# A change to a kernel

A Trainium2 kernel in raw Bass. Each change is traced through the code before it is run; then its result is given, and at the end why.

## The inputs

From the reference program:

~~~python
kernel_name = 'mk_metaformer_d1_conv_nchw256_r4_0c400a'
_drawn_inputs = setup_inputs
def setup_inputs(seed: int=0):
    np.random.seed(seed)
    _w = jnp.asarray
    def _rec_inputs():
        import jax
        import jax.numpy as jnp
        _gk = jax.random.key(seed)
        x = -0.0003957 + 1 * jax.random.normal(jax.random.fold_in(_gk, 1), (16, 64, 56, 56), jnp.float32)
        return x
    x = _rec_inputs()
    def _L0_conv_setup():
        import jax, jax.numpy as jnp
        import numpy as np
        B, C, H, W = (16, 64, 56, 56)
        K = 7
        G = 16
        RR = 4
        CR = C // RR
        EPS = 1e-05
        key = jax.random.key(seed)
        ks = jax.random.split(key, 7)
        s1 = 1.0 / np.sqrt(C)
        s2 = 1.0 / np.sqrt(CR)
        return {'x': jax.random.normal(ks[0], (B, C, H, W), jnp.float32), 'w1': jax.random.uniform(ks[1], (CR, C), jnp.float32, -s1, s1), 'b1': jax.random.uniform(ks[2], (CR,), jnp.float32, -s1, s1), 'gamma': jnp.ones((CR,), jnp.float32), 'beta': jnp.zeros((CR,), jnp.float32), 'w2': jax.random.uniform(ks[3], (K * K * G, CR), jnp.float32, -s2, s2), 'b2': jax.random.uniform(ks[4], (K * K * G,), jnp.float32, -s2, s2)}
    _L0_conv_all = _L0_conv_setup()
    _L0_conv_in = {k: v for k, v in _L0_conv_all.items() if k in ('w1', 'b1', 'gamma', 'beta', 'w2', 'b2')}
    del _L0_conv_all
    def _L0_ffn_setup():
        import jax, jax.numpy as jnp
        import numpy as np
        TOP_K = 2
        key = jax.random.key(seed)
        ks = jax.random.split(key, 4)
        B, L, D, H, E = (8, 1024, 64, 256, 8)
        s = 0.02
        return {'x': jax.random.normal(ks[0], (B, L, D), jnp.float32), 'Wg': jax.random.normal(ks[1], (D, E), jnp.float32) * s, 'bg': jnp.zeros((E,), jnp.float32), 'W1': jax.random.normal(ks[2], (E, D, H), jnp.float32) * s, 'b1': jnp.zeros((E, H), jnp.float32), 'W2': jax.random.normal(ks[3], (E, H, D), jnp.float32) * s, 'b2': jnp.zeros((E, D), jnp.float32)}
    _L0_ffn_all = _L0_ffn_setup()
    _L0_ffn_in = {k: v for k, v in _L0_ffn_all.items() if k in ('Wg', 'bg', 'W1', 'b1', 'W2', 'b2')}
    del _L0_ffn_all
    return {'x': x, 'L0_conv_w1': _L0_conv_in['w1'], 'L0_conv_b1': _L0_conv_in['b1'], 'L0_conv_gamma': _L0_conv_in['gamma'], 'L0_conv_beta': _L0_conv_in['beta'], 'L0_conv_w2': _L0_conv_in['w2'], 'L0_conv_b2': _L0_conv_in['b2'], 'L0_ffn_Wg': _L0_ffn_in['Wg'], 'L0_ffn_bg': _L0_ffn_in['bg'], 'L0_ffn_W1': _L0_ffn_in['W1'], 'L0_ffn_b1': _L0_ffn_in['b1'], 'L0_ffn_W2': _L0_ffn_in['W2'], 'L0_ffn_b2': _L0_ffn_in['b2']}
def setup_inputs(seed=0):
    import zlib
    import numpy as np
    out = dict(_drawn_inputs(seed))
    spreads = {'L0_conv_gamma': (1.0, 0.2),
     'L0_conv_beta': (0.0, 0.1),
     'L0_ffn_bg': (0.0, 0.496),
     'L0_ffn_b1': (0.0, 0.8),
     'L0_ffn_b2': (0.0, 0.368)}
    factors = {'L0_conv_b1': 8.0, 'L0_ffn_Wg': 2.804, 'L0_ffn_W1': 8.0, 'L0_ffn_W2': 7.475}
    for name, (base, spread) in spreads.items():
        noise = np.random.default_rng([zlib.crc32(name.encode()), seed]).standard_normal(out[name].shape)
        drawn = base * np.exp(spread * noise) if base else spread * noise
        out[name] = jnp.asarray(drawn.astype(out[name].dtype))
    for name, factor in factors.items():
        out[name] = (out[name] * factor).astype(out[name].dtype)
    return out
~~~

## The kernel

This version passes the check below. Parts that the changes do not touch are left out, as marked.

~~~python
from contextlib import ExitStack
import concourse.bass as bass
from concourse import mybir
F32 = mybir.dt.float32
F32R = mybir.dt.float32r
I32 = mybir.dt.int32
U32 = mybir.dt.uint32
ALU = mybir.AluOpType
ACT = mybir.ActivationFunctionType
AX_X = mybir.AxisListType.X
P = 128
B, C, H, W = 16, 64, 56, 56
# ... lines 13 to 19 left out
E = 8
# ... lines 21 to 31 left out
TOKENS = B * HW
# ... lines 33 to 37 left out
BB = BATCH * GROUP
DUOS = E * (E - 1) // 2
TILE_BLOCKS = 3
TILE = TILE_BLOCKS * P
TILES = (TOKENS + DUOS * (TILE - 1)) // TILE
# ... lines 43 to 96 left out
class ExpertTables:
    def __init__(self, nc, kept):
        def sb(name, shape, dt=F32):
            return kept.enter_context(nc.sbuf_tensor("moe_" + name, shape, dt))
# ... lines 101 to 114 left out
        self.blank = sb("blank", [P, TILE_BLOCKS, ROW])
# ... lines 116 to 139 left out
def norm_stage(nc, x, conv_w1, conv_b1, gamma, beta, conv_w2, conv_b2, xs, rs, ones_rows, vf,
# ... lines 141 to 145 left out
    with ExitStack() as ctx:
        def sb(name, shape, dt=F32):
            return ctx.enter_context(nc.sbuf_tensor(name, shape, dt))
# ... lines 149 to 229 left out
        def _(sp):
            x_pairs = x.rearrange("(p i) c h w -> p (i c) (h w)", i=PARITY)
            def load(pair):
                if pair >= 2:
                    sp.wait_ge(x_in[pair % 2], pair // 2 * 16)
                sp.dma_start(xin[:, pair, :], x_pairs[pair]).then_inc(x_in[pair % 2], 16)
# ... lines 236 to 286 left out
        def _(pool):
# ... lines 288 to 372 left out
            pool.iota(tab.blank[:, :, ROW_ID:ROW_ID + 1].bitcast(I32), pattern=[[0, TILE_BLOCKS], [0, 1]],
# ... lines 374 to 377 left out
            for n in range(2):
# ... lines 379 to 385 left out
                pool.tensor_tensor(w1_lo[:, cols], w1_raw[:, :], w1_hi[:, cols].bitcast(F32),
                                   ALU.subtract).then_inc(w_lo, 1)
                pool.wait_ge(w_lo, n + 1)
        @block.scalar
        def _(act):
# ... lines 391 to 400 left out
            def center_and_square(it, k):
# ... lines 402 to 404 left out
                nc.scalar.activation(cen[k % 4][:, :, :], cen_ps[k % 2][:, :, 0:T],
                                     ACT.Copy).then_inc(cen_out, 1)
# ... lines 407 to 443 left out
        def _(pe):
            pe.wait_ge(shaped, 2)
            pe.wait_ge(cleared, CLEARED)
            def center_unit(it, k):
# ... lines 448 to 451 left out
                pair = xin[:, bass.ds(it * 2 + k % 2, 1), :].rearrange("p u n -> p (u n)")
                for t in range(2):
                    at = (2 * (k // 2) + t) * T
                    mm = nc.tensor.matmul(cen_ps[k % 2][:, t, 0:T], center[:, :],
                                          pair[:, at:at + T], start=True, stop=True)
# ... lines 457 to 511 left out
        def _(dve):
# ... lines 513 to 563 left out
            nc.vector.tensor_tensor(chan[:, 2:3], chan[:, 1:2], chan[:, 4:5], ALU.subtract).then_inc(bn_own, 1)
# ... lines 565 to 575 left out
            nc.vector.tensor_tensor(ab[0:CR, 1:2], gb[:, 1:2], chan[:, 5:6], ALU.subtract).then_inc(bn_own, 1)
# ... lines 577 to 579 left out
def conv_stage(nc, xs, rs, ones_rows, vf, co, affine, pick):
# ... lines 581 to 586 left out
    with ExitStack() as ctx:
        def sb(name, shape, dt=F32):
            return ctx.enter_context(nc.sbuf_tensor(name, shape, dt))
# ... lines 590 to 686 left out
        def _(pool):
            def step(it, k):
                if k % PARITY == 0:
# ... lines 690 to 692 left out
                    pool.tensor_tensor(band_lo[slot][:, :], band[slot][:, :],
                                       band_hi[slot][:, :].bitcast(F32), ALU.subtract).then_inc(b_lo, 1)
                for r in range(STRIPS):
# ... lines 696 to 698 left out
                    pool.tensor_tensor(xq_lo[slot][rows, 0:XP], xq[slot][rows, 0:XP],
                                       xq_hi[slot][rows, 0:XP].bitcast(F32), ALU.subtract).then_inc(x_lo_pool, 1)
            rounds(pool, STEPS, PER, 0, step)
        @block.scalar
        def _(act):
            def split_band(it, k):
# ... lines 705 to 707 left out
                nc.scalar.activation(band_hi[slot][:, :], band[slot][:, :], ACT.Copy).then_inc(b_hi, 1)
            def split_maps(it, k, r):
# ... lines 710 to 715 left out
                nc.scalar.activation(xq_hi[slot][rows, :], xq[slot][rows, :], ACT.Copy).then_inc(x_hi, 1)
            def evacuate(it, k, s):
# ... lines 718 to 720 left out
                nc.scalar.activation(ob[s][:, :], o_ps[s][:, 0:CN], ACT.Copy).then_inc(ob_done, 1)
# ... lines 722 to 791 left out
        def _(dve):
            def low_part(it, k, r):
# ... lines 794 to 796 left out
                nc.vector.tensor_tensor(xq_lo[slot][rows, XP:XN], xq[slot][rows, XP:XN],
                                        xq_hi[slot][rows, XP:XN].bitcast(F32), ALU.subtract).then_inc(x_lo_dve, 1)
# ... lines 799 to 825 left out
def gate_stage(nc, x, co, tables, ident, centered, gates, token_rows, tile_table):
    XC, PSB, SQ = 3, 4, 2
    tab = tables
    with ExitStack() as ctx:
        def sb(name, shape, dt=F32):
            return ctx.enter_context(nc.sbuf_tensor("gate_" + name, shape, dt))
# ... lines 832 to 849 left out
        upper = sb("upper", [P, BB])
        lower = sb("lower", [P, BB])
# ... lines 852 to 914 left out
        def _(sp):
# ... lines 916 to 933 left out
            for d in range(DUOS):
                row = sp.value_load(tail_i[0:1, d:d + 1], min_val=0, max_val=SPARE - TILE)
# ... lines 936 to 951 left out
        def _(act):
            def unit(n):
                act.wait_ge(unit_done, n + 1)
                now = u_ps[n % PSB][:, 0:GROUP * GATE_COLS].rearrange("p (j c) -> p j c", c=GATE_COLS)[:, :, 0:C]
                nc.scalar.activation(centered[:, n, :, :], now, ACT.Copy).then_inc(cen_out, 1)
# ... lines 957 to 1011 left out
        def _(dve):
# ... lines 1013 to 1028 left out
            def batch(b):
# ... lines 1030 to 1060 left out
                nc.vector.tensor_tensor(gap[:, :], top2[:, :], top1[:, :], ALU.subtract).then_inc(gap_done, 1)
# ... lines 1062 to 1067 left out
                nc.vector.tensor_tensor(upper[:, :], best1[:, :], best2[:, :], ALU.max).then_inc(own, 1)
                nc.vector.tensor_tensor(lower[:, :], best1[:, :], best2[:, :], ALU.min).then_inc(own, 1)
                nc.vector.tensor_tensor(side[:, :], best1[:, :], best2[:, :], ALU.is_gt).then_inc(own, 1)
                dve.wait_ge(own, base + 16)
                nc.vector.tensor_scalar(less2[:, :], upper[:, :], -2.0, None, ALU.add).then_inc(own, 1)
                dve.wait_ge(own, base + 17)
                nc.vector.scalar_tensor_tensor(tri[:, :], upper[:, :], -1.0, less2[:, :],
                                               ALU.add, ALU.mult).then_inc(own, 1)
                dve.wait_ge(own, base + 18)
                nc.vector.scalar_tensor_tensor(duo[:, :], tri[:, :], 0.5, lower[:, :],
# ... lines 1078 to 1083 left out
                for part, op in ((slice(0, HALF_DUOS), ALU.add), (slice(HALF_DUOS, DUOS), ALU.subtract)):
# ... lines 1085 to 1114 left out
                nc.vector.tensor_tensor(upto[:, :, :], upto[:, :, :],
                                        start[:, :].unsqueeze(2).broadcast_to([P, DUOS, BB]), ALU.add).then_inc(own, 1)
                dve.wait_ge(own, base + 32)
                nc.vector.tensor_tensor(upto[:, :, :], upto[:, :, :], hot[:, :, :], ALU.mult).then_inc(own, 1)
                dve.wait_ge(own, base + 33)
                nc.vector.tensor_reduce(place[:, :], upto[:, :, :].rearrange("p d j -> p j d"), AX_X,
                                        ALU.add).then_inc(own, 1)
                dve.wait_ge(own, base + 34)
                nc.vector.tensor_copy(index[b % 2][:, :], place[:, :]).then_inc(placed, 1)
            dve.wait_ge(set_up, 3)
            for b in range(BATCHES):
                for k in range(BATCH):
                    unit(b * BATCH + k)
                batch(b)
            nc.vector.tensor_scalar(signed[:, 0:HALF_DUOS], running[:, 0:HALF_DUOS], 1.0, None,
                                    ALU.add).then_inc(tab_own, 1)
            nc.vector.tensor_scalar(signed[:, HALF_DUOS:], running[:, HALF_DUOS:], -1.0, None,
                                    ALU.add).then_inc(tab_own, 1)
            dve.wait_ge(tab_own, 2)
            nc.vector.tensor_tensor(tail[:, :], signed[:, :], tab.duo_at[:, 0:DUOS], ALU.add).then_inc(tab_own, 1)
            nc.vector.scalar_tensor_tensor(total[:, :], signed[:, :], -1.0, signed[:, :], ALU.mult,
                                           ALU.max).then_inc(tab_own, 1)
            dve.wait_ge(tab_own, 3)
            nc.vector.tensor_copy(tail_i[:, :], tail[:, :]).then_inc(tail_done, 1)
            dve.wait_ge(tab_own, 4)
            nc.vector.tensor_scalar(near[:, :], total[:, :], 1.0 / TILE, None, ALU.mult).then_inc(tab_own, 1)
            dve.wait_ge(tab_own, 5)
            nc.vector.tensor_copy(nearf[:, :], near[:, :]).then_inc(tab_own, 1)
            dve.wait_ge(tab_own, 6)
            nc.vector.scalar_tensor_tensor(short[:, :], nearf[:, :], float(TILE), total[:, :],
                                           ALU.mult, ALU.is_lt).then_inc(tab_own, 1)
            dve.wait_ge(tab_own, 7)
            nc.vector.tensor_tensor(tiles[:, :], nearf[:, :], short[:, :], ALU.add).then_inc(tab_own, 1)
            dve.wait_ge(tab_own, 8)
            nc.vector.tensor_tensor_scan(ends[:, :], tab.every_p[:, 0:DUOS], tiles[:, :], 0.0,
                                         ALU.mult, ALU.add).then_inc(tab_own, 1)
            dve.wait_ge(tab_own, 9)
            nc.vector.tensor_tensor(begin[:, :], ends[:, :], tiles[:, :], ALU.subtract).then_inc(tab_own, 1)
            nc.vector.tensor_tensor(passed[:, :, :], tab.tile_no[:, :].unsqueeze(2).broadcast_to([P, 2, DUOS]),
                                    ends[:, :].unsqueeze(1).broadcast_to([P, 2, DUOS]), ALU.is_ge).then_inc(tab_own, 1)
            dve.wait_ge(tab_own, 10)
            nc.vector.tensor_tensor(begin[:, :], begin[:, :], tab.duo_step[:, :], ALU.mult).then_inc(tab_own, 1)
            dve.wait_ge(tab_own, 12)
            nc.vector.tensor_tensor(offset[:, 0:DUOS], begin[:, :], tab.duo_at[:, 0:DUOS], ALU.add).then_inc(tab_own, 1)
            nc.vector.tensor_copy(offset[:, DUOS:], tab.duo_at[:, DUOS:]).then_inc(tab_own, 1)
            dve.wait_ge(tab_own, 14)
            nc.vector.tensor_tensor(skip[:, :], offset[:, 1:], offset[:, 0:DUOS], ALU.subtract).then_inc(tab_own, 1)
            nc.vector.tensor_reduce(duo_of[:, :], passed[:, :, :], AX_X, ALU.add).then_inc(tab_own, 1)
            dve.wait_ge(tab_own, 15)
            nc.vector.tensor_tensor(jumped[:, :, :], passed[:, :, :],
                                    skip[:, :].unsqueeze(1).broadcast_to([P, 2, DUOS]), ALU.mult).then_inc(tab_own, 1)
            dve.wait_ge(tab_own, 16)
            nc.vector.tensor_tensor(over[:, :, :], duo_of[:, :].unsqueeze(2).broadcast_to([P, 2, E - 2]),
                                    tab.steps[:, :].unsqueeze(1).broadcast_to([P, 2, E - 2]),
                                    ALU.is_ge).then_inc(tab_own, 1)
            nc.vector.tensor_scalar(down[:, :], duo_of[:, :], float(HALF_DUOS), -2.0, ALU.is_ge,
                                    ALU.mult).then_inc(tab_own, 1)
            nc.vector.tensor_scalar(spent[:, :], duo_of[:, :], float(DUOS), 1.0, ALU.is_ge,
                                    ALU.add).then_inc(tab_own, 1)
            dve.wait_ge(tab_own, 17)
            nc.vector.tensor_reduce(half[:, :], jumped[:, :, :], AX_X, ALU.add).then_inc(tab_own, 1)
            dve.wait_ge(tab_own, 20)
            nc.vector.tensor_tensor(down[:, :], down[:, :], spent[:, :], ALU.add).then_inc(tab_own, 1)
            nc.vector.tensor_reduce(more[:, :], over[:, :, :], AX_X, ALU.add).then_inc(tab_own, 1)
            dve.wait_ge(tab_own, 22)
            nc.vector.scalar_tensor_tensor(down[:, :], tab.tile_no[:, :], float(TILE), down[:, :],
                                           ALU.mult, ALU.mult).then_inc(tab_own, 1)
            dve.wait_ge(tab_own, 24)
            nc.vector.tensor_tensor(half[:, :], half[:, :], down[:, :], ALU.add).then_inc(tab_own, 1)
            nc.vector.tensor_scalar(table[:, :, 1], more[:, :], -1.0, float(E - 2), ALU.mult,
                                    ALU.add).then_inc(tab_own, 1)
            nc.vector.scalar_tensor_tensor(table[:, :, 3], more[:, :], 1.0, more[:, :], ALU.add,
                                           ALU.mult).then_inc(tab_own, 1)
            dve.wait_ge(tab_own, 25)
            nc.vector.tensor_scalar(table[:, :, 0], half[:, :], offset[:, 0:1], None, ALU.add).then_inc(tab_own, 1)
            dve.wait_ge(tab_own, 27)
            nc.vector.scalar_tensor_tensor(table[:, :, 2], table[:, :, 3], 0.5, duo_of[:, :], ALU.mult,
                                           ALU.subtract).then_inc(tab_own, 1)
            dve.wait_ge(tab_own, 29)
            nc.vector.tensor_scalar(table[:, :, 2], table[:, :, 2], float(E - 1), None, ALU.add).then_inc(tab_own, 1)
# ... lines 1195 to 1201 stand in the diff
        def sb(name, shape, dt=F32):
            return ctx.enter_context(nc.sbuf_tensor("exp_" + name, shape, dt))
        def ps(name, shape):
            return ctx.enter_context(nc.psum_tensor("exp_" + name, shape, F32))
        def sem(name):
            return ctx.enter_context(nc.semaphore("exp_" + name))
# ... lines 1208 to 1214 stand in the diff
        wy = sb("wy", [P, TILE_BLOCKS, 2, C])
        mix = [sb(f"mix{i}", [P, TILE_BLOCKS, C]) for i in range(3)]
        h_ps = [ps(f"h_ps{i}", [P, 512]) for i in range(HT)]
        x_ps = ps("x_ps", [P, 512])
        y_ps = [ps(f"y_ps{i}", [P, 512]) for i in range(2)]
        t_ps = ps("t_ps", [P, 512])
        spec_in = sem("spec_in")
        xt_in = [sem(f"xt_in{i}") for i in range(XT)]
        pack_in = [sem(f"pack_in{i}") for i in range(WT)]
        high = sem("high")
        low = sem("low")
        turned = sem("turned")
        tok_done = sem("tok_done")
        h_done = sem("h_done")
        gelu_done = sem("gelu_done")
        y_done = sem("y_done")
        first_out = sem("first_out")
        second_out = sem("second_out")
        back = sem("back")
        scaled = sem("scaled")
        mixed_done = sem("mixed_done")
        mix_out = [sem(f"mix_out{i}") for i in range(3)]
        block = ctx.enter_context(nc.Block())
        @block.sync
# ... lines 1239 to 1259 stand in the diff
                pool.wait_ge(mixed_done, t + 1)
                for j in range(TILE_BLOCKS):
                    pool.indirect_dma_start(
                        out=mixed[:, :],
                        out_offset=bass.IndirectOffsetOnAxis(
                            ap=xt[t % XT][:, j, ROW_ID:ROW_ID + 1].bitcast(U32), axis=0),
                        in_=mix[t % 3][:, j, :], in_offset=None,
                        bounds_check=TOKENS - 1, oob_is_err=False).then_inc(mix_out[t % 3], 16)
            for i in range(3):
                pool.wait_ge(mix_out[i], len(range(i, TILES, 3)) * TILE_BLOCKS * 16)
        @block.scalar
# ... lines 1271 to 1279 stand in the diff
                if t >= 2:
                    act.wait_ge(y_done, t - 1)
                e, blk = hb // BLK, hb % BLK
                nc.scalar.activation(hid[n % 8][:, :], h_ps[n % HT][:, 0:N], ACT.Gelu,
                                     bias=pack[t % WT][:, e, PACK_B1 + blk:PACK_B1 + blk + 1]).then_inc(gelu_done, 1)
            def first(t):
                act.wait_ge(y_done, t + 1)
                if t >= 2:
# ... lines 1288 to 1300 stand in the diff
        def _(pe):
            def turn(t):
                pe.wait_ge(low, t + 1)
                pe.wait_ge(high, t + 1)
                if t >= 1:
# ... lines 1306 to 1312 stand in the diff
                n = t * 4 + hb
                if hb == 0:
                    pe.wait_ge(tok_done, t + 1)
                    pe.wait_ge(pack_in[t % WT], (t // WT + 1) * 2 * 16)
                if n >= HT:
                    pe.wait_ge(gelu_done, n - HT + 1)
                e, blk = hb // BLK, hb % BLK
                for at, last in ((0, False), (PACK_LO, True)):
                    cols = slice(at + P * blk, at + P * (blk + 1))
                    mm = nc.tensor.matmul(h_ps[n % HT][:, 0:N], pack[t % WT][:, e, cols].bitcast(F32R),
                                          tok[t % 2][:, :], start=not last, stop=last)
                mm.then_inc(h_done, 1)
            def outputs(t):
                pe.wait_ge(gelu_done, t * 4 + 4)
                if t >= 2:
                    pe.wait_ge(first_out, t - 1)
                    pe.wait_ge(second_out, t - 1)
                for blk in range(BLK):
                    for e in range(2):
                        at = PACK_W2 + C * blk
                        mm = nc.tensor.matmul(y_ps[t % 2][C * e:C * (e + 1), 0:N], pack[t % WT][:, e, at:at + C],
                                              hid[(t * 4 + BLK * e + blk) % 8][:, :],
                                              start=blk == 0, stop=blk == BLK - 1)
                mm.then_inc(y_done, 1)
            def turn_back(t):
                pe.wait_ge(first_out, t + 1)
                pe.wait_ge(second_out, t + 1)
                if t >= 1:
                    pe.wait_ge(scaled, t)
                for j in range(TILE_BLOCKS):
                    mm = nc.tensor.transpose(t_ps[:, P * j:P * (j + 1)], ysb[t % 2][:, P * j:P * (j + 1)],
                                             ident[:, :])
                mm.then_inc(back, 1)
            turn(0)
            for t in range(TILES + 2):
                if t < TILES:
                    hidden(t, 0)
                    hidden(t, 1)
                if t + 1 < TILES:
                    turn(t + 1)
                if 0 <= t - 1 < TILES:
                    outputs(t - 1)
                if t < TILES:
                    hidden(t, 2)
                    hidden(t, 3)
                if 0 <= t - 2 < TILES:
                    turn_back(t - 2)
        @block.vector
# ... lines 1361 to 1368 stand in the diff
                    dve.wait_ge(h_done, (t - 1) * 4)
                nc.vector.tensor_copy(tok[t % 2][:, :], x_ps[:, 0:N]).then_inc(tok_done, 1)
            def second(t):
                dve.wait_ge(y_done, t + 1)
                if t >= 2:
                    dve.wait_ge(back, t - 1)
                nc.vector.tensor_scalar(ysb[t % 2][C:P, :], y_ps[t % 2][C:P, 0:N],
                                        pack[t % WT][C:P, 1, PACK_B2:PACK_B2 + 1], None,
                                        ALU.add).then_inc(second_out, 1)
            def weigh(t):
                dve.wait_ge(back, t + 1)
                if t >= 1:
                    dve.wait_ge(mixed_done, t)
                by = xt[t % XT][:, :, ROW_LOW:ROW_HIGH + 1].unsqueeze(3).broadcast_to([P, TILE_BLOCKS, 2, C])
                nc.vector.tensor_tensor(wy[:, :, :, :],
                                        t_ps[:, 0:N].rearrange("p (j e c) -> p j e c", e=2, c=C),
                                        by, ALU.mult).then_inc(scaled, 1)
                dve.wait_ge(scaled, t + 1)
                if t >= 3:
# ... lines 1388 to 1399 stand in the diff
                    weigh(t - 2)
def merge_stage(nc, mixed, centered, gates, ident, out):
    DUAL = CHUNKS // 2
    RING = 3
    with ExitStack() as ctx:
        def sb(name, shape, dt=F32):
            return ctx.enter_context(nc.sbuf_tensor("merge_" + name, shape, dt))
        def sem(name):
            return ctx.enter_context(nc.semaphore("merge_" + name))
        yt = [sb(f"yt{i}", [P, 2, GROUP, C]) for i in range(RING)]
        part = sb("part", [P, 2, GROUP, C])
        whole = [sb(f"whole{i}", [P, GROUP, 2, C]) for i in range(2)]
        res = [sb(f"res{i}", [P, CHUNK]) for i in range(RING)]
        o_ps = [ctx.enter_context(nc.psum_tensor(f"merge_ps{i}", [P, 1024], F32)) for i in range(2)]
        yt_in = [sem(f"yt_in{i}") for i in range(RING)]
        added = sem("added")
        ready = sem("ready")
        turned = sem("turned")
        copied = sem("copied")
        res_out = [sem(f"res_out{i}") for i in range(RING)]
        pieces = [sum(n * CHUNK // HW != (n * CHUNK + CHUNK - 1) // HW for n in (2 * d, 2 * d + 1)) + 2
                  for d in range(DUAL)]
        block = ctx.enter_context(nc.Block())
        @block.sync
        def _(sp):
            flat = out.rearrange("b c h w -> b c (h w)")
            def load(d):
                if d >= RING:
                    sp.wait_ge(added, d - RING + 1)
                sp.dma_start(yt[d % RING][:, :, :, :].rearrange("p u j c -> p u (j c)"),
                             mixed[2 * CHUNK * d:2 * CHUNK * (d + 1), :]
                             .rearrange("(u p j) c -> p u (j c)", u=2, p=P)).then_inc(yt_in[d % RING], 16)
            def store(d):
                sp.wait_ge(copied, d + 1)
                for h in range(2):
                    n = 2 * d + h
                    at, end = n * CHUNK, (n + 1) * CHUNK
                    while at < end:
                        img, s = at // HW, at % HW
                        size = min(end - at, HW - s)
                        to = at - n * CHUNK
                        sp.dma_start(flat[img][:, s:s + size],
                                     res[d % RING][C * h:C * (h + 1), to:to + size]).then_inc(res_out[d % RING], 16)
                        at += size
            for d in range(DUAL + 2):
                if d < DUAL:
                    load(d)
                if d >= 2:
                    store(d - 2)
            for i in range(RING):
                sp.wait_ge(res_out[i], sum(pieces[i::RING]) * 16)
        @block.vector
        def _(dve):
            for d in range(DUAL):
                dve.wait_ge(yt_in[d % RING], (d // RING + 1) * 16)
                if d >= 1:
                    dve.wait_ge(ready, d)
                nc.vector.tensor_tensor(part[:, :, :, :], yt[d % RING][:, :, :, :],
                                        centered[:, 2 * d:2 * d + 2, :, :], ALU.add).then_inc(added, 1)
                dve.wait_ge(added, d + 1)
                if d >= 2:
                    dve.wait_ge(turned, d - 1)
                mean = gates[:, 2 * d:2 * d + 2, :, E:E + 1].broadcast_to([P, 2, GROUP, C])
                nc.vector.tensor_tensor(whole[d % 2][:, :, :, :].rearrange("p j u c -> p u j c"),
                                        part[:, :, :, :], mean, ALU.add).then_inc(ready, 1)
        @block.tensor
        def _(pe):
            for d in range(DUAL):
                pe.wait_ge(ready, d + 1)
                if d >= 2:
                    pe.wait_ge(copied, d - 1)
                for j in range(GROUP):
                    mm = nc.tensor.transpose(o_ps[d % 2][:, P * j:P * (j + 1)],
                                             whole[d % 2][:, j, :, :].rearrange("p u c -> p (u c)"), ident[:, :])
                mm.then_inc(turned, 1)
        @block.scalar
        def _(act):
            for d in range(DUAL):
                act.wait_ge(turned, d + 1)
                if d >= RING:
                    act.wait_ge(res_out[d % RING], sum(pieces[d % RING:d:RING]) * 16)
                nc.scalar.activation(res[d % RING][:, :], o_ps[d % 2][:, 0:CHUNK], ACT.Copy).then_inc(copied, 1)
# ... lines 1482 to 1501 left out
~~~

## The check

Each version is built for the chip and then run in the instruction-level simulator with its race detector on. The run must end, and the outputs must be finite and agree with the reference within bounds. A version can fail by a data race, a semaphore race, a deadlock, NaN or inf, wrong values, a read of memory that it has not written, or a refusal by the build. The simulator fills memory that was never written with NaN and refuses most reads of bytes that still belong to an earlier tile.

## Change 1, to the kernel above

~~~diff
--- before.py
+++ after.py
@@ -1195,7 +1195,7 @@
             dve.wait_ge(tab_own, 30)
             nc.vector.tensor_copy(table_i[:, :, :], table[:, :, :]).then_inc(table_done, 1)
 def expert_stage(nc, packs, token_rows, tile_table, mixed, ident):
-    XT, WT, HT = 6, 3, 4
+    XT, WT, HT, PT = 9, 3, 4, 4
     N = TILE
     BLK = HID // P
     with ExitStack() as ctx:
@@ -1208,7 +1208,7 @@
         spec = sb("spec", [1, TILES, 4], I32)
         xt = [sb(f"xt{i}", [P, TILE_BLOCKS, ROW]) for i in range(XT)]
         pack = [sb(f"pack{i}", [P, 2, PACK]) for i in range(WT)]
-        pair = [sb(f"pair{i}", [P, TILE_BLOCKS, 2, C], F32R) for i in range(2)]
+        pair = [sb(f"pair{i}", [P, TILE_BLOCKS, 2, C], F32R) for i in range(PT)]
         tok = [sb(f"tok{i}", [P, N], F32R) for i in range(2)]
         hid = [sb(f"hid{i}", [P, N]) for i in range(8)]
         ysb = [sb(f"ysb{i}", [P, N]) for i in range(2)]
@@ -1239,21 +1239,30 @@
         def _(sp):
             sp.dma_start(spec[:, :, :], tile_table[0:TILES, :].rearrange("(u t) c -> u t c", u=1)).then_inc(spec_in, 16)
             sp.wait_ge(spec_in, 16)
-            for t in range(TILES):
+            def load_rows(t):
                 row = sp.value_load(spec[0:1, t, 0:1], min_val=0, max_val=SPARE)
-                lower = sp.value_load(spec[0:1, t, 1:2], min_val=0, max_val=E - 1)
-                upper = sp.value_load(spec[0:1, t, 2:3], min_val=0, max_val=E - 1)
                 if t >= XT:
                     sp.wait_ge(mix_out[t % 3], (t // 3 - XT // 3 + 1) * TILE_BLOCKS * 16)
                 sp.dma_start(xt[t % XT][:, :, :],
                              token_rows[bass.ds(row, TILE), :].rearrange("(p j) c -> p j c", p=P)
                              ).then_inc(xt_in[t % XT], 16)
+            def load_pack(t):
+                lower = sp.value_load(spec[0:1, t, 1:2], min_val=0, max_val=E - 1)
+                upper = sp.value_load(spec[0:1, t, 2:3], min_val=0, max_val=E - 1)
                 if t >= WT:
                     sp.wait_ge(first_out, t - WT + 1)
                     sp.wait_ge(second_out, t - WT + 1)
                 for i, expert in enumerate((lower, upper)):
                     sp.dma_start(pack[t % WT][:, i, :], packs[bass.ds(expert, 1), :, :]
                                  .rearrange("u p n -> (u p) n")).then_inc(pack_in[t % WT], 16)
+            load_rows(0)
+            load_pack(0)
+            load_rows(1)
+            load_rows(2)
+            for t in range(1, TILES):
+                if t + 2 < TILES:
+                    load_rows(t + 2)
+                load_pack(t)
         @block.gpsimd
         def _(pool):
             for t in range(TILES):
@@ -1271,9 +1280,9 @@
         def _(act):
             def take_high(t):
                 act.wait_ge(xt_in[t % XT], (t // XT + 1) * 16)
-                if t >= 2:
-                    act.wait_ge(turned, t - 1)
-                nc.scalar.activation(pair[t % 2][:, :, 0, :], xt[t % XT][:, :, 0:C], ACT.Copy).then_inc(high, 1)
+                if t >= PT:
+                    act.wait_ge(turned, t - PT + 1)
+                nc.scalar.activation(pair[t % PT][:, :, 0, :], xt[t % XT][:, :, 0:C], ACT.Copy).then_inc(high, 1)
             def gelu(t, hb):
                 n = t * 4 + hb
                 act.wait_ge(h_done, n + 1)
@@ -1288,13 +1297,14 @@
                     act.wait_ge(back, t - 1)
                 nc.scalar.activation(ysb[t % 2][0:C, :], y_ps[t % 2][0:C, 0:N], ACT.Identity,
                                      bias=pack[t % WT][0:C, 0, PACK_B2:PACK_B2 + 1]).then_inc(first_out, 1)
-            take_high(0)
+            for t in range(3):
+                take_high(t)
             for t in range(TILES + 1):
                 for hb in range(4):
                     if t < TILES:
                         gelu(t, hb)
-                    if hb == 0 and t + 1 < TILES:
-                        take_high(t + 1)
+                    if hb == 0 and t + 3 < TILES:
+                        take_high(t + 3)
                     if hb == 2 and t > 0:
                         first(t - 1)
         @block.tensor
@@ -1306,7 +1316,7 @@
                     pe.wait_ge(tok_done, t)
                 for j in range(TILE_BLOCKS):
                     mm = nc.tensor.transpose(x_ps[:, P * j:P * (j + 1)],
-                                             pair[t % 2][:, j, :, :].rearrange("p a c -> p (a c)").bitcast(F32),
+                                             pair[t % PT][:, j, :, :].rearrange("p a c -> p (a c)").bitcast(F32),
                                              ident[:, :])
                 mm.then_inc(turned, 1)
             def hidden(t, hb):
@@ -1361,8 +1371,8 @@
         def _(dve):
             def take_low(t):
                 dve.wait_ge(high, t + 1)
-                nc.vector.tensor_tensor(pair[t % 2][:, :, 1, :], xt[t % XT][:, :, 0:C],
-                                        pair[t % 2][:, :, 0, :].bitcast(F32), ALU.subtract).then_inc(low, 1)
+                nc.vector.tensor_tensor(pair[t % PT][:, :, 1, :], xt[t % XT][:, :, 0:C],
+                                        pair[t % PT][:, :, 0, :].bitcast(F32), ALU.subtract).then_inc(low, 1)
             def take_turned(t):
                 dve.wait_ge(turned, t + 1)
                 if t >= 2:
@@ -1388,12 +1398,14 @@
                     dve.wait_ge(mix_out[t % 3], t // 3 * TILE_BLOCKS * 16)
                 nc.vector.tensor_tensor(mix[t % 3][:, :, :], wy[:, :, 0, :], wy[:, :, 1, :],
                                         ALU.add).then_inc(mixed_done, 1)
-            take_low(0)
+            for t in range(3):
+                take_low(t)
             take_turned(0)
             for t in range(TILES + 2):
                 if t + 1 < TILES:
-                    take_low(t + 1)
                     take_turned(t + 1)
+                if t + 3 < TILES:
+                    take_low(t + 3)
                 if 0 <= t - 1 < TILES:
                     second(t - 1)
                 if 0 <= t - 2 < TILES:
~~~

### Trace

1. The diff, in order. Constants: `XT` 6 to 9, new `PT = 4`. Buffers: `pair` goes from 2 to `PT` slots, and `xt` and `xt_in` from 6 to 9 by way of `XT`. Sync queue: the tile loop is split into `load_rows` (row value, `mix_out` wait, `xt`, `xt_in`) and `load_pack` (expert values, `first_out`/`second_out` waits, `pack`, `pack_in`), with rows issued two tiles ahead. Scalar queue: `take_high` uses slot `t % PT`, waits on `turned`, and runs three tiles ahead. PE `turn` reads `pair[t % PT]`. Vector queue: `take_low` uses `pair[t % PT]`, runs three tiles ahead, and now stands after `take_turned(t + 1)`.

2. Trip counts. TOKENS = 16·56·56 = 50176, DUOS = 28, TILE = 384, so TILES = (50176 + 28·383) // 384 = 60900 // 384 = 158. The sync order is rows 0, pack 0, rows 1, rows 2; then t=1 gives rows 3, pack 1; t=2 gives rows 4, pack 2; t=155 gives rows 157, pack 155; t=156 and 157 give packs only. Rows 0..157 and packs 0..157 are each issued once, in rising order, so the counts for `xt_in` and `pack_in` hold.

3. Does the `xt` reuse wait still name the right scatter? `(t // 3 - XT // 3 + 1) * TILE_BLOCKS * 16` at t=9 gives (3-3+1)·48 = 48 on `mix_out[0]`, which is tile 0. At t=100 the slot is 1 and the former tenant is tile 91; the value is (33-3+1)·48 = 1488, and tile 91 is number 31 on `mix_out[1]`, since 91//3+1 = 31. Since 9 is a multiple of 3, the tenant shares the semaphore. At t=157 the tenant is 148: (52-3+1) = 50 and 148//3+1 = 50. The formula matches.

4. Can other increments satisfy that wait? Tile 3 also adds to `mix_out[0]`. The Trainium skill's DMA page warns that two DMAs in flight on one semaphore can fill each other's count. Here `weigh(3)` runs `dve.wait_ge(mix_out[t % 3], t // 3 * TILE_BLOCKS * 16)`, that is 48, before writing `mix[0]` and incrementing `mixed_done`, and the pool waits `mixed_done` at 4 before scattering tile 3. So tile 3 adds nothing until tile 0 has its full 48. Inside a tile the three scatters are waited for as a sum.

5. Do all readers of an `xt` slot precede that scatter's completion? The readers are `take_high(t)`, `take_low(t)`, `weigh(t)` and the pool's offsets. The chain is high, low, `turned`, `tok_done`, `h_done`, `gelu_done`, `y_done`, `first_out`/`second_out`, `back`, `mixed_done`, scatter. Every link is a completion semaphore. The refill for t+9 comes behind the scatter of t, so `xt_in[t % 9]` also cannot reach its second 16 before the first wait passed. Ordered.

6. `pair` slots. `take_high(t)` writes `pair[t % 4]` with `act.wait_ge(turned, t - PT + 1)`. At t=4 it waits for 1, which is the transpose of tile 0 from slot 0; at t=157 it waits for 154, which is tile 153, slot 1, and 157 % 4 = 1. Tiles 0..3 take fresh slots without a wait. Could the vector engine still be reading the high part of tile t-4? `turn(t-4)` waits `low` at t-3, so `turned` implies that the subtraction finished. `take_low(t)` writes the other half only after `high` at t+1, behind the same `turned` wait. PE's read waits both `low` and `high` at t+1, and both counters rise in tile order. No gap.

7. Is a byte of `pair` read before it is written? High covers `[:, :, 0, :]` and low `[:, :, 1, :]`, together all of it, for each of four slots, under the one index `t % PT` in all three engines. `xt` is filled whole by each load. Dtypes and shapes are as in the replaced lines.

8. Vector order. The old loop ran `take_low(t+1)` and then `take_turned(t+1)`. The new one runs lows 0, 1, 2, turned 0, then at t=0 turned 1, low 3; at t=1 turned 2, low 4. `turn(t+1)` needs `low` at t+2, supplied at vector trip t-2 or the prologue. `take_turned(t+1)` still waits `turned` at t+2, and `h_done` at 4t before overwriting `tok`. `x_ps` is rewritten only after `tok_done`. The last low, tile 157, comes at t=154.

9. Could the longer lead deadlock? At scalar trip t, after `gelu(t, 0)`, `take_high(t+3)` waits for rows t+3. The sync queue issues these after `load_pack(t)`, which waits `first_out` and `second_out` at t-2, that is tile t-3. `first(t-3)` stands in scalar trip t-2, already past. `second(t-3)` stands in vector trip t-2, behind `take_low(t+1)`, which needs `take_high(t+1)` of scalar trip t-2, also past. Rows t+3 further wait for the scatter of tile t-6, from `weigh(t-6)` in vector trip t-4 and `turn_back(t-6)` in PE trip t-4. All lie behind.

10. Start of that cycle with numbers. Before pack 3 (waiting `first_out` at 1) the sync queue has issued rows 0..5 and packs 0..2. Scalar: highs 0, 1, 2; trip 0 takes high 3 with no `turned` wait; trip 1 takes high 4 with `turned` 1; trip 2 takes high 5 from rows already issued, after `first(0)` in trip 1. PE trip 1 does `outputs(0)`, so `first(0)` and `second(0)` complete without rows 6. Trip 3's high 6 needs rows 6, issued after pack 3, hence after tile 0's outputs. It advances.

11. The middle of the cycle on PE: `hidden(t, 0)` needs `tok_done` t+1 (vector trip t-1), pack t and `gelu_done` 4t-3 (scalar trip t-1). Vector trip t may stall at `take_low(t+3)` for `high`; that needs `gelu(t, 0)`, hence `hidden(t, 0)`, neither behind vector trip t. At the tail, `load_pack(157)` waits for 155, tile 154, and no high or low remains beyond 157. Progress holds to the end.

12. `pack` reuse: `load_pack(t)` keeps both waits, so its three-slot ring is protected as printed: the readers in `hidden`, `gelu` and `outputs` all lie before `y_done`, and the two bias readers make the counts. The registers: `row`, `lower` and `upper` are each used inside the function that loads them, and the bounds arguments are unchanged.

13. Space. `pair` adds 2·3·2·64·4 = 3072 B per partition; `xt` adds 3·3·ROW·4, with ROW above 64 from the field names, so more than 2304 B. Growth is more than 5376 B. `ROW`, `PACK` and the kept buffers are left out, so no total can be formed. Three semaphores are added. No PSUM tensor changes.

14. Weighing. No access was found unordered, the slot formulas agree with the deeper rings, and no waiting cycle arises. The riskiest new access is the scalar write to `pair[t % PT]` three tiles ahead, closed by `act.wait_ge(turned, t - PT + 1)`; next is the refill of nine `xt` slots, closed by the `mix_out` wait. What remains open is the unseen space total. The forecast is that the version passes.

Verdict before the run: it passes the check (chance of passing: 93 in 100).

### Result

The version passed the check. It also gave the right result on a Trainium2 chip.

## Why change 1 passed

A near version deadlocked:

~~~text
DeadlockException: Deadlock detected!
simulate(): machine quiescent with 11 timeline(s) still parked — deadlock:
  Core 0: ACT waits for SP, SP waits for ACT.
  The program has branches, so an instruction said to be still to come may never run.
  Core 0: ACT is stuck at I-18006 (EventSemaphore, just before kernel.py:1276): exp_xt_in4 (Sem190) is 0 and must be >= 16. SP I-9506 (DMACopy, kernel.py:1248) would add 16, but comes 15 instructions after I-9464, where SP is stuck; 17 more instructions would add to it.
[cut]
~~~

From that version to this one:

~~~diff
--- before.py
+++ after.py
@@ -1240,8 +1240,6 @@
             sp.dma_start(spec[:, :, :], tile_table[0:TILES, :].rearrange("(u t) c -> u t c", u=1)).then_inc(spec_in, 16)
             sp.wait_ge(spec_in, 16)
-            for t in range(TILES):
+            def load_rows(t):
                 row = sp.value_load(spec[0:1, t, 0:1], min_val=0, max_val=SPARE)
-                lower = sp.value_load(spec[0:1, t, 1:2], min_val=0, max_val=E - 1)
-                upper = sp.value_load(spec[0:1, t, 2:3], min_val=0, max_val=E - 1)
                 if t >= XT:
                     sp.wait_ge(mix_out[t % 3], (t // 3 - XT // 3 + 1) * TILE_BLOCKS * 16)
@@ -1249,4 +1247,7 @@
                              token_rows[bass.ds(row, TILE), :].rearrange("(p j) c -> p j c", p=P)
                              ).then_inc(xt_in[t % XT], 16)
+            def load_pack(t):
+                lower = sp.value_load(spec[0:1, t, 1:2], min_val=0, max_val=E - 1)
+                upper = sp.value_load(spec[0:1, t, 2:3], min_val=0, max_val=E - 1)
                 if t >= WT:
                     sp.wait_ge(first_out, t - WT + 1)
@@ -1255,4 +1256,12 @@
                     sp.dma_start(pack[t % WT][:, i, :], packs[bass.ds(expert, 1), :, :]
                                  .rearrange("u p n -> (u p) n")).then_inc(pack_in[t % WT], 16)
+            load_rows(0)
+            load_pack(0)
+            load_rows(1)
+            load_rows(2)
+            for t in range(1, TILES):
+                if t + 2 < TILES:
+                    load_rows(t + 2)
+                load_pack(t)
         @block.gpsimd
         def _(pool):
~~~

The easiest place to break is the sync queue's order against `take_high(t + 3)`, which the scalar queue runs ahead of its own `first(t - 1)`. The new loop issues `load_rows(t + 2)` before `load_pack(t)`. Rows t+3 therefore stand behind no pack later than `load_pack(t)`, whose `first_out` wait is t-2, met by `first(t-3)` in scalar trip t-2. That trip is already over when trip t asks for rows t+3.

The near version kept rows and pack of one tile together. Rows 4 then came after pack 3, whose `sp.wait_ge(first_out, t - WT + 1)` asks for 1. `first(0)` supplies it in scalar trip 1 at `hb == 2`, after `take_high(4)` at `hb == 0`. The message shows the cycle: ACT stuck on `exp_xt_in4` at 0, needing 16; SP stuck at I-9464, with the load I-9506 fifteen instructions later; "SP waits for ACT". The printed part of the message does not name SP's wait, but of the counts on which this sync queue waits (`spec_in`, `mix_out`, `first_out`, `second_out`) the scalar queue raises only `first_out`.

Here `load_rows(4)` is issued at t=2, before pack 2 and pack 3. The rule comes from the code: each queue runs in order, so a load another engine needs must not stand behind a wait that only that engine's later work meets.

The trace in hindsight. The forecast was right. Steps 9 and 10 decided it: rows t+3 lie behind pack t, pack t behind tile t-3, and rows 0..5 are issued before pack 3's wait; the near version's deadlock is the cycle these steps rule out. Recounted and agreeing: 158 tiles, 1488 for tile 91, `turned` 154 at tile 157, the last low, tile 157, at t=154. Step 13 rested on left-out lines and a guess of `ROW`; the passing build settles that the buffers fit. The run also settles steps 4 to 7 on ordering and coverage in the simulator, and the chip gave the right result.

To carry over. When an engine is made to prefetch several tiles ahead, check that the queue issuing those loads runs as far ahead. Compare each load's place with the waits before it, and find in which trip of the prefetching engine those waits are met.
